# A change to a kernel

A Trainium2 kernel in raw Bass. Each change is traced through the code before it is run; then its result is given, and at the end why.

## The inputs

From the reference program:

~~~python
kernel_name = 'mk_gps_d1_gnn_r8_4f17bc'
~~~

The reference program's inputs, by name, type and shape:

~~~text
x: float32 [1250, 1024]
src: int32 [21250]
dst: int32 [21250]
L0_gnn_W: float32 [1024, 1024]
L0_gnn_b: float32 [1024]
L0_mix_Wq: float32 [1024, 1024]
L0_mix_bq: float32 [1024]
L0_mix_Wk: float32 [1024, 1024]
L0_mix_bk: float32 [1024]
L0_mix_Wv: float32 [1024, 1024]
L0_mix_bv: float32 [1024]
L0_mix_Wo: float32 [1024, 1024]
L0_mix_bo: float32 [1024]
L0_ffn_norm1_w: float32 [1024]
L0_ffn_norm2_w: float32 [1024]
L0_ffn_qkv_w: float32 [3072, 1024]
L0_ffn_qkv_b: float32 [3072]
L0_ffn_out_w: float32 [1024, 1024]
L0_ffn_out_b: float32 [1024]
L0_ffn_gate_w: float32 [8, 1024]
L0_ffn_w1: float32 [8, 256, 1024]
L0_ffn_b1: float32 [8, 256]
L0_ffn_w2: float32 [8, 256, 1024]
L0_ffn_b2: float32 [8, 256]
L0_ffn_w3: float32 [8, 1024, 256]
L0_ffn_b3: float32 [8, 1024]
~~~

## The kernel

This version passes the check below. Parts that the changes do not touch are left out, as marked.

~~~python
import numpy as np
import concourse.bass as bass
from concourse import mybir
from contextlib import ExitStack
F32 = mybir.dt.float32
F32R = mybir.dt.float32r
F16 = mybir.dt.float16
I32 = mybir.dt.int32
ALU = mybir.AluOpType
ACT = mybir.ActivationFunctionType
AX = mybir.AxisListType
N = 1250
D = 1024
TT, TP = 10, 125
# ... lines 15 to 18 left out
EXPERTS, HID = 8, 256
# ... lines 20 to 26 left out
def build(nc, io):
    ctx = ExitStack()
    with ctx:
# ... lines 30 to 65 left out
        def sem(name):
            name = before(name)[0]
            if name not in sems:
                sems[name] = ctx.enter_context(nc.semaphore(name))
            return sems[name]
        base = nc.sbuf_base + (-nc.sbuf_base) % 32
        A0 = base
# ... lines 73 to 78 left out
        def at(name, shape, dt, off):
            return nc.alloc_sbuf_tensor_at(name, shape, dt, offset=off, align_bytes=16)
# ... lines 81 to 92 left out
        PS = ctx.enter_context(nc.psum_tensor("products", [128, 2, 1536], F32))
        PX = ctx.enter_context(nc.psum_tensor("small_products", [128, 2, 512], F32))
# ... lines 95 to 99 left out
        L = [pair(f"slab{b}", 1280, L0 + 10240 * b) for b in range(2)]
        ident = const("ident", 128)
# ... lines 102 to 115 left out
        small = const("small", 8)
# ... lines 117 to 154 left out
        CTS = scratch("comb_cols", EXPERTS, N, F32)
        G = scratch_pair("g_cols", 2 * D, N)
        SORTED = scratch("sorted_rows", 128 * SC, 2)
        V, S, P, SP, TE = nc.vector, nc.scalar, nc.gpsimd, nc.sync, nc.tensor
        def wait(eng, name, value):
            if isinstance(value, int) and value <= 0:
                return
            eng.wait_ge(sem(name), before(name)[1] + value)
        def apart(eng):
            eng.sem_inc(sem("apart"), 1)
        def rounds(eng, n):
            yield 0
            with eng.Fori(1, n) as i:
                yield i
        def product(out, lhs, rhs, kts, kp, m, chunks, rw, lw=None, last=True, come=None):
            lw = lw or m
            first, ins = True, None
            for kt in range(kts):
                if come:
                    come(kt)
                for l, rs in ((lhs[0], (rhs[0], rhs[1])), (lhs[1], (rhs[0],))):
                    for r in rs:
                        for off, n in chunks:
                            end = kt == kts - 1 and l is lhs[1] and last
                            ins = TE.matmul(out[0:m, off:off + n], l[0:kp, kt * lw:kt * lw + m],
# ... lines 180 to 183 left out
        def enter(eng, ph):
            for name, value in ends[ph]:
                wait(eng, name, value)
# ... lines 187 to 206 left out
        def copy_words(eng, out, in_):
            ap = [v.bitcast(F32) if v.dtype == F32R else v for v in (out, in_)]
            return eng.dma_start(ap[0], ap[1])
# ... lines 210 to 215 left out
        def store_xnT(sp, t0, t1):
            wait(sp, "ln_rt", t1)
            for part in (0, 1):
                copy_words(sp, XNT[part].rearrange("(k p) c -> p k c", p=128)[:, :, t0 * TP:t1 * TP],
                             xnT[part][:, :].rearrange("p (k c) -> p k c", k=KT)[:, :, t0 * TP:t1 * TP])\
                    .then_inc(sem("xnT_stored"), 16)
        def fetch_raw(eng, ph, src, dst, pieces):
            per = pieces // 4
            for q in range(4):
                copy_words(eng, dst[2][:, q * per * D:(q + 1) * per * D].rearrange("p (k c) -> p k c", k=per),
                           src.rearrange("(k p) c -> p k c", p=128)[:, q * per:(q + 1) * per, :])\
                    .then_inc(sem(f"{ph}_rr{q}"), 16)
        def store_tile_pair(sp, dst, t, name):
            for part, buf in ((0, HI), (1, LO)):
                copy_words(sp, dst[part].rearrange("(k p) c -> p k c", p=128)[:, :, t * TP:(t + 1) * TP],
                             buf[:, 0:KT * TP].rearrange("p (k c) -> p k c", k=KT)).then_inc(sem(name), 16)
        def row_stream(sp, ph, load, rows_in, rows_out, first=None):
            def rows(s, c):
                copy_words(sp, T2[0:TP, 512 * c:512 * c + 512], rows_in[bass.ds(s * TP, TP), 512 * c:512 * c + 512])\
                    .then_inc(sem(f"{ph}_in{c}"), 16)
            def sums(s, c):
                copy_words(sp, rows_out[bass.ds(s * TP, TP), 512 * c:512 * c + 512], T1[0:TP, 512 * c:512 * c + 512])\
# ... lines 238 to 250 left out
            with sp.Fori(0, TT // 2 - 1) as i:
# ... lines 252 to 260 left out
        EX2 = A0 + 80000 - 16384
# ... lines 262 to 264 left out
        EX3 = A0 + 65536
# ... lines 266 to 269 left out
        SA = A0 + 65536 + 8192 + 512
# ... lines 271 to 279 left out
        assert SM + 320 <= A0 + 80000
# ... lines 281 to 292 left out
        AD = A0 + 50016 + (-(A0 + 50016)) % 32
# ... lines 294 to 300 left out
        q_st = [at(f"q_stack{b}", [128, N], F32R, A0 + 5024 * b) for b in range(2)]
        k_st = [[at(f"k_stack{b}{p}", [128, N], F32R, A0 + 5024 * (2 + 2 * b + p)) for p in range(2)] for b in range(2)]
        v_st = [at(f"v_stack{b}", [128, TT * 128], F32R, A0 + 5024 * 6 + 5120 * b) for b in range(2)]
        A1 = A0 + 5024 * 6 + 10240
# ... lines 305 to 316 left out
        combB = at("comb_bcast", [128, EXPERTS, N], F32, A0)
        combT = at("combT", [128, N], F32, A0 + 40032)
        logT = at("logitsT", [128, N], F32, A0 + 45056)
        lg = at("logits", [128, 8], F32, A0 + 50112)
        m8 = at("top8", [128, 8], F32, A0 + 50144)
        top_i = at("top_index", [128, 8], mybir.dt.uint32, A0 + 50176)
        top_f = at("top_index_f", [128, 8], F32, A0 + 50208)
        eight = at("expert_number", [128, 8], F32, A0 + 54608)
# ... lines 325 to 331 stand in the diff
        b3r = at("b3_rows", [128, D], F32, A0 + 131072 + 33024)
        assert A0 + 131072 + 33024 + 4096 <= RAW0
        NT = 2 * TT
        GROUPS = {"c": (8, 10), "b": (4, 8), "a": (0, 4)}
        def due(r, j):
            return j < NT and (j >= 0 or not isinstance(r, int))
        def windows(eng, window):
            for r in rounds(eng, HEADS // 2):
# ... lines 340 to 343 left out
        def group_bank(g, b, k):
            if g == "c":
                return PS[0:TP, b, 1250 + k * TP:1250 + k * TP + TP]
            return PX[0:TP, "ab".index(g), k * TP:k * TP + TP]
        def group_read(g, b):
            k0, k1 = GROUPS[g]
            v = PS[0:TP, b, 1250:1500] if g == "c" else PX[0:TP, "ab".index(g), 0:4 * TP]
# ... lines 351 to 356 left out
        def _(sp):
            def load_slab_raw(ph, src, s, b):
                copy_words(sp, RAW[:, b, :], src[s].rearrange("p k m -> p (k m)")).then_inc(sem(f"{ph}_raw{b}"), 16)
            def load_slab(ph, src, s, b, kts, kp, m):
                for part in (0, 1):
                    v = src[part].rearrange("(k p) c -> p k c", p=kp)[:, :, bass.ds(s * m, m)]
                    copy_words(sp, L[b][part][0:kp, 0:kts * m].rearrange("p (k c) -> p k c", k=kts), v)\
                        .then_inc(sem(f"{ph}_slab{b}"), 16)
            def stream(ph, n, load, store, chunks, used="_mm", ahead=None, late=None):
# ... lines 366 to 371 left out
                with sp.Fori(0, n // 2 - 1) as i:
# ... lines 373 to 385 left out
            def store_pair(ph, dst, rows, chunks, p):
                def go(s, c, h):
                    off, n = chunks[c]
                    for part, buf in ((0, HI), (1, LO)):
                        copy_words(sp, dst[part][bass.ds(s * rows, rows), off:off + n],
                                     buf[0:rows, 512 * h:512 * h + n]).then_inc(sem(f"{ph}_st{h}"), 16)
                return go
            for t, k in ((bq, "bq"), (bv, "bv"), (bqk, "bqk"), (b1, "b1"), (b2, "b2"), (n1w, "n1"), (n2w, "n2"),
                         (ident, "ident")):
                copy_words(sp, t[:, :], io[k]).then_inc(sem("consts"), 16)
            for t in range(TT + 2):
                if t < TT:
# ... lines 398 to 400 left out
                    copy_words(sp, [T1, T2][b][0:TP, :], io["x"][t * TP:(t + 1) * TP, :]).then_inc(sem(f"ln_x{b}"), 16)
# ... lines 402 to 419 left out
            def rows_resident(src, dst, t, name):
                for part in (0, 1):
                    cols = slice(t * D, t * D + D) if isinstance(t, int) else bass.ds(t * D, D)
                    copy_words(sp, dst[part][0:TP, cols], src[part][bass.ds(t * TP, TP), :]).then_inc(sem(name), 16)
# ... lines 424 to 426 left out
            copy_words(sp, bias_b[0:TP, :], io["bk"].partition_broadcast(TP)).then_inc(sem("k_bias"), 16)
            stream("q", 8, raw_q, store_pair("q", QT, 128, CH_N, 128), CH_N, "_split", lambda b: slab_k(b, b),
                   lambda: wait(sp, "xnT_stored", 64))
            for k, t in (("src", edge_src_i), ("dst", edge_dst_i)):
                copy_words(sp, t[0:TP, :], io[k].rearrange("(p c) -> p c", p=TP)).then_inc(sem("edges"), 16)
            copy_words(sp, below[:, :], io["below"]).then_inc(sem("edges"), 16)
            copy_words(sp, bias_a[0:TP, :], io["bg"].partition_broadcast(TP)).then_inc(sem("g_bias"), 16)
# ... lines 434 to 461 left out
            def mix_first():
                copy_words(sp, bias_a[0:TP, :], io["bo"].partition_broadcast(TP)).then_inc(sem("o_bias"), 16)
# ... lines 464 to 467 left out
            copy_words(sp, sorted_e[:, :, :].rearrange("p c e -> p (c e)"),
                       SORTED.rearrange("(p c) e -> p (c e)", p=128)).then_inc(sem("sorted_in"), 16)
            enter(sp, "deg")
            def rt_part(name, part, k0, k1, c0, c1):
                copy_words(sp, rT[part][:, :].rearrange("p (k c) -> p k c", k=KT)[:, k0:k1, c0:c1],
                           RT[part].rearrange("(k p) c -> p k c", p=128)[:, k0:k1, c0:c1]).then_inc(sem(name), 16)
            early = 7
            for t in range(TT + 2):
                if t < TT:
                    if t >= 1:
                        wait(sp, "gnn_x1", t)
                    copy_words(sp, T2[0:TP, :], ACC[t * TP:(t + 1) * TP, :]).then_inc(sem("gnn_acc"), 16)
# ... lines 480 to 485 left out
                    copy_words(sp, X1[t * TP:(t + 1) * TP, :], T1[0:TP, :]).then_inc(sem("gnn_sx"), 16)
# ... lines 487 to 498 left out
            for t, k in ((cosT, "cos"), (sinT, "sin")):
                copy_words(sp, t[:, :], io[k]).then_inc(sem("rope_tables"), 16)
# ... lines 501 to 504 left out
            copy_words(sp, bias_a[0:TP, :], io["bv2"].partition_broadcast(TP)).then_inc(sem("v2_bias"), 16)
            def store_v(s, c, h):
                for part, buf in ((0, HI), (1, LO)):
                    dst = VR.rearrange("t (h e d) -> t h e d", h=HEADS, e=2)[bass.ds(s * TP, TP), 8 * c:8 * c + 8, part, :]
                    copy_words(sp, dst, buf[0:TP, 512 * h:512 * h + 512].rearrange("t (h d) -> t h d", h=8))\
# ... lines 510 to 512 left out
            def load_head(h, b):
                for part in (0, 1):
                    half = slice(64 * part, 64 * part + 64)
                    copy_words(sp, q_st[b][half, :], QK[part][bass.ds(h * HD, HD), :]).then_inc(sem(f"head{b}"), 16)
                    for dup in (0, 1):
                        copy_words(sp, k_st[b][part][64 * dup:64 * dup + 64, :],
                                     QK[part][bass.ds(h * HD + D, HD), :]).then_inc(sem(f"head{b}"), 16)
                copy_words(sp, v_st[b][0:TP, :].rearrange("p (k c) -> p k c", k=TT),
                             VR.rearrange("(k p) c -> p k c", p=TP)[:, :, bass.ds(h * 128, 128)])\
                    .then_inc(sem(f"head{b}"), 16)
            def store_out(h, hb, g):
                pb = (hb * 5 + g) % 2
                wait(sp, "att_olo", h * 5 + g + 1)
                for part, buf in ((0, o_hi), (1, o_lo)):
                    copy_words(sp, AT[part][bass.ds(h * HD, HD), 250 * g:250 * g + 250],
# ... lines 528 to 530 left out
            with sp.Fori(0, HEADS // 2 - 1) as i:
# ... lines 532 to 542 left out
            copy_words(sp, bias_a2[0:TP, :], io["ob"].partition_broadcast(TP)).then_inc(sem("ob_bias"), 16)
            def load_x1(t):
                copy_words(sp, x_op[t % 2][0:TP, :], X1[t * TP:(t + 1) * TP, :]).then_inc(sem(f"op_x1{t % 2}"), 16)
            load_x1(0)
            for t in range(TT):
# ... lines 548 to 551 left out
                    if t >= 1:
                        wait(sp, "op_st", 16 * t)
                    load_x1(t + 1)
                wait(sp, "op_xy", t + 1)
                copy_words(sp, XY[t * TP:(t + 1) * TP, :], x_op[t % 2][0:TP, :]).then_inc(sem("op_st"), 16)
            copy_words(sp, RAW[:, 0, :], io["gate"].rearrange("p k m -> p (k m)")).then_inc(sem("gate_raw0"), 16)
# ... lines 558 to 569 stand in the diff
                    copy_words(sp, G[part][bass.ds(r * 128, 128), off:off + n],
                                 buf[:, 512 * h:512 * h + n]).then_inc(sem(f"ex_st{h}"), 16)
            def store_expert(e):
                for j in range(2):
# ... lines 574 to 584 stand in the diff
            for b in (0, 1):
                wait(sp, "ex_split", 4 * EXPERTS - 4 + b + 1)
                load_slab_raw("ex", io["W12"], 4 * EXPERTS - 4 + b + 2, b)
            store_expert(EXPERTS - 1)
            enter(sp, "ex")
            def load_g(s, b):
                for part in (0, 1):
                    copy_words(sp, LG[b][part][:, :].rearrange("p (k c) -> p k c", k=16),
                                 G[part].rearrange("(k p) c -> p k c", p=128)[:, :, bass.ds(s * TP, TP)])\
                        .then_inc(sem(f"w3_slab{b}"), 16)
                copy_words(sp, ct_tile[b][0:EXPERTS, 0:TP], CTS[:, bass.ds(s * TP, TP)]).then_inc(sem(f"w3_slab{b}"), 16)
# ... lines 596 to 602 left out
        def _(pool):
            def split_piece(ph, dst, j):
                cols = slice(j * D, (j + 1) * D) if isinstance(j, int) else bass.ds(j * D, D)
# ... lines 606 to 610 left out
            def split_slabs(ph, n, behind=None):
                for r in rounds(pool, n // 2):
# ... lines 613 to 645 left out
            def wv2_piece(r):
                if isinstance(r, int):
# ... lines 648 to 652 left out
            for r in rounds(pool, HEADS // 2):
                for j in range(2 * TT):
# ... lines 655 to 658 left out
                    P.tensor_scalar(prob[j % 4][0:TP, :], prob[j % 4][0:TP, :], rr[0:TP, b:b + 1], 1.0, ALU.mult, ALU.mult)\
                        .then_inc(sem("att_norm"), 1)
            enter(pool, "att")
            wait(pool, "op_mm", 10)
            P.iota(eight[:, :], [[1, 8]], base=0, channel_multiplier=0, allow_small_or_imprecise_dtypes=True)\
                .then_inc(sem("gate_iota"), 1)
            wait(pool, "gate_raw0", 16)
            P.tensor_copy(L[0][0][:, 0:1024], RAW[:, 0, :]).then_inc(sem("gate_sh"), 1)
# ... lines 667 to 673 stand in the diff
                        wait(pool, f"ex_raw{b}", 32 * r + 16 * j + 16)
                        wait(pool, "ex_mm", 4 * r + 2 * j + b - 1)
                        apart(pool)
                        P.tensor_copy(L[b][0][:, 0:1024], RAW[:, b, :]).then_inc(sem("ex_sh"), 1)
                        wait(pool, "ex_sh", 4 * r + 2 * j + b + 1)
                        P.tensor_tensor(L[b][1][:, 0:1024], RAW[:, b, :], L[b][0][:, 0:1024].bitcast(F32),
                                        ALU.subtract).then_inc(sem("ex_split"), 1)
            enter(pool, "ex")
            pool.dma_start(b3r[0:EXPERTS, :], io["b3"]).then_inc(sem("b3_in"), 16)
        @block.tensor
        def _(pe):
            def slabs(ph, n, slab_unit, kts, kp, m, rhs, rw, chunks, per_ev, ev, split, prev=None, come=None, after_first=None):
                for r in rounds(pe, n // 2):
                    for b in (0, 1):
# ... lines 688 to 692 left out
                        start = isinstance(r, int)
                        if prev and start:
                            wait(pe, prev[0], prev[1] - (1 - b) * prev[2])
                        ins = product(PS[:, b, :], L[b], rhs, kts, kp, m, chunks, rw,
                                      come=come if start and b == 0 else None)
                        ins.then_inc(sem(ph + "_mm"), 1)
# ... lines 699 to 705 left out
            def transposes(ph, src, t):
                wait(pe, ph + "_nb", t + 1)
                wait(pe, ph + "_tv", t)
                for f in range(KT):
                    ins = TE.transpose(PX[:, f // 4, (f % 4) * TP:(f % 4) * TP + TP],
                                       src[0:TP, f * 128:f * 128 + 128], ident[0:TP, 0:TP])
                ins.then_inc(sem(ph + "_tr"), 1)
# ... lines 713 to 716 left out
            def sort_sums():
                wait(pe, "edges", 48)
                wait(pe, "sort_tile_n", 1)
                TE.matmul(PX[0:TP, 0, 0:TT], below[0:TP, 0:TP], tile_n[0:TP, :], start=True, stop=True)
                TE.matmul(PX[0:TP, 1, 0:TT], ones_r[0:TP, 0:TP].bitcast(F32), tile_n[0:TP, :], start=True, stop=True)\
# ... lines 722 to 728 left out
            for off, n in CH_D:
                for kt in range(TT):
                    for part in (0, 1):
                        ins = TE.matmul(PS[:, 0, off:off + n], ones_r[0:TP, :], kres[part][0:TP, kt * D + off:kt * D + off + n],
                                        start=kt == 0 and part == 0, stop=kt == TT - 1 and part == 1)
            ins.then_inc(sem("ks_mm"), 1)
# ... lines 735 to 737 left out
            for f in range(KT):
                ins = TE.transpose(PX[:, f // 4, (f % 4) * 128:(f % 4) * 128 + 128], ksb[:, f * 128:f * 128 + 128],
                                   ident[:, :])
            ins.then_inc(sem("ks_tr"), 1)
# ... lines 742 to 744 left out
            for r in rounds(pe, TT // 2):
                for b in (0, 1):
                    wait(pe, f"mix_slab{b}", 32 * r + 32)
                    wait(pe, "mix_v", 2 * (2 * r + b - 1))
                    for kt in range(KT):
                        for n3, (l, rk) in enumerate(((0, ksT_hi), (0, ksT_lo), (1, ksT_hi))):
                            TE.matmul(PS[0:TP, b, 1024:1026], L[b][l][:, kt * TP:kt * TP + TP], rk[:, 2 * kt:2 * kt + 2],
# ... lines 752 to 754 left out
            for r in rounds(pe, GRANULES // 2):
                for b in (0, 1):
                    wait(pe, "adj_ev", 2 * r + b - 1)
                    for k in range(GC):
# ... lines 759 to 761 left out
                        for off, n in CH_N:
                            ins = TE.matmul(PS[0:TP, b, off:off + n], oh_dst[:, k, 0:TP], oh_src[:, k, off:off + n],
                                            start=k == 0, stop=k == GC - 1)
                        ins.then_inc(sem("oh_used"), 1)
            enter(pe, "adj")
            wait(pe, "count_sum", TT - 1)
            for i in range(TT):
                ins = TE.matmul(PX[0:TP, 0, 2 * i:2 * i + 2], count_sum[0:TP, i * TP:i * TP + TP], ones2[0:TP, :],
                                start=True, stop=True)
            ins.then_inc(sem("deg_mm"), 1)
# ... lines 772 to 790 left out
            def scores(r, j):
# ... lines 792 to 798 left out
                for part in (0, 1):
                    for off, w in CH_N:
                        ins = TE.matmul(PS[0:TP, b, off:off + w], q_st[hb][:, j % TT * TP:j % TT * TP + TP],
                                        k_st[hb][part][:, off:off + w], start=part == 0, stop=part == 1)
                ins.then_inc(sem("att_sc"), 1)
            def transpose_probs(r, j, g):
# ... lines 805 to 812 left out
                for k in range(k0, k1):
                    ins = TE.transpose(group_bank(g, b, k - k0), prob[j % 4][0:TP, k * TP:k * TP + TP], ident[0:TP, 0:TP])
                ins.then_inc(sem("att_tr" + g), 1)
            def values(r, j):
# ... lines 817 to 821 left out
                for k in range(TT):
                    for part in (0, 1):
                        ins = TE.matmul(PX[:, 0, 0:250], v_st[hb][0:TP, k * 128:k * 128 + 128],
                                        pT[pb][part][0:TP, k * 250:k * 250 + 250],
                                        start=k == 0 and part == 0, stop=k == TT - 1 and part == 1)
                ins.then_inc(sem("att_pv"), 1)
# ... lines 828 to 842 left out
                    wait(pe, f"op_slab{b}", 32 * (t // 2 + 1))
                    wait(pe, "op_y", t - 1)
                    product(PS[:, b, :], L[b], wo2, KT, 128, TP, CH_D, D,
                            come=made("op_res", 1) if t == 0 else None).then_inc(sem("op_mm"), 1)
                if t >= 2:
                    transposes("op", nb13[t % 2], t - 2)
# ... lines 849 to 868 stand in the diff
                for b in (0, 1):
                    wait(pe, f"w3_slab{b}", 48 * r + 48)
                    wait(pe, "w3_v", 2 * (2 * r + b - 1))
                    product(PS[:, b, :], LG[b], w3, 2 * KT, 128, TP, CH_D, D, last=False,
                            come=made("w3_res", 1) if isinstance(r, int) and b == 0 else None)
                    for off, n in CH_D:
                        ins = TE.matmul(PS[0:TP, b, off:off + n], ct_tile[b][0:EXPERTS, 0:TP],
                                        b3r[0:EXPERTS, off:off + n], start=False, stop=True)
                    ins.then_inc(sem("w3_mm"), 1)
        @block.scalar
        def _(act):
            def stage_hi(ph, n, chunks, src):
                per = len(chunks)
                for r in rounds(act, n // 2):
                    for b in (0, 1):
                        for c in range(per):
# ... lines 885 to 890 left out
                            S.copy(HI[0:rows, 512 * h:512 * h + w], src[0:rows, 512 * h:512 * h + w])\
                                .then_inc(sem(ph + "_hi"), 1)
            def resident_raw_hi(ph, dst, pieces):
                for j in range(pieces):
                    wait(act, f"{ph}_rr{4 * j // pieces}", 16)
                    cols = slice(j * D, (j + 1) * D)
                    S.copy(dst[0][:, cols], dst[2][:, cols]).then_inc(sem(ph + "_rh"), 1)
            for t in range(TT + 1):
                if t < TT:
                    wait(act, "ln_var", t + 1)
                    S.activation(rstd[0:TP, :], small[0:TP, 0:1], ACT.Sqrt).then_inc(sem("ln_sd"), 1)
                if t >= 1:
# ... lines 903 to 905 left out
                    S.copy(ln_stage[u % 2][0][0:TP, :], nb[u % 2][0:TP, :]).then_inc(sem("ln_hi"), 1)
                    wait(act, "ln_tv", u + 1)
                    S.copy(xnT[0][:, :].rearrange("p (k c) -> p k c", k=KT)[:, :, u * TP:(u + 1) * TP],
                           tv[:, :].rearrange("p (k c) -> p k c", k=KT)).then_inc(sem("ln_nh"), 1)
            enter(act, "ln")
            def stage_elu(ph, n, chunks, rows):
                per = len(chunks)
                for r in rounds(act, n // 2):
                    for b in (0, 1):
                        for c in range(per):
# ... lines 916 to 920 left out
                            S.activation(T2[0:rows, cols], T2[0:rows, cols], ACT.Exp).then_inc(sem(ph + "_e"), 1)
                            wait(act, ph + "_val", g + 1)
                            wait(act, f"{ph}_st{h}", 32 * (r * per + q // 2))
                            S.copy(HI[0:rows, cols], T1[0:rows, cols]).then_inc(sem(ph + "_hi"), 1)
# ... lines 925 to 930 left out
            def resident_hi(ph, dst):
                for r in rounds(act, 4):
                    for b in (0, 1):
                        wait(act, ph + "_mm", 2 * r + b + 1)
                        for c, (off, w) in enumerate(CH_D):
                            S.copy(dst[0][:, bass.ds(r * (2 * D) + (b * D + off), w)], PS[:, b, off:off + w])\
# ... lines 937 to 946 left out
            for r in rounds(act, GRANULES // 2):
                for b in (0, 1):
# ... lines 949 to 952 left out
                    S.activation(distance[:, :], iota[:, :], ACT.Abs, bias=neg_src[:, bass.ds(GC * g + GC - 1, 1)])\
                        .then_inc(sem("oh_distance"), 1)
                    wait(act, "oh_distance", g + 1)
                    S.activation(oh_src[:, GC - 1, :], distance[:, :], ACT.Relu, bias=ones2[:, 0:1], scale=-1.0)\
                        .then_inc(sem("oh_by_act"), 1)
            wait(act, "deg_mm", 1)
            S.activation(dis[0:TP, :], PX[0:TP, 0, 0:2 * TT].rearrange("p (t e) -> p t e", e=2)[:, :, 0],
# ... lines 960 to 962 left out
            def gnn_slab(t):
                b = t % 2
                wait(act, "gnn_mm", t - 1)
                S.copy(L[b][0][0:TP, 0:TT * TP].rearrange("p (k c) -> p k c", k=TT),
                       cv[0:TP, :, t * TP:t * TP + TP]).then_inc(sem("gnn_sh"), 1)
            gnn_slab(0)
            for t in range(TT + 2):
                if t + 1 < TT:
                    gnn_slab(t + 1)
                if t < TT:
                    wait(act, "gnn_var", t + 1)
                    S.activation(rstd[0:TP, :], small[0:TP, 0:1], ACT.Sqrt).then_inc(sem("gnn_sd"), 1)
                    wait(act, "gnn_u", t + 1)
                    wait(act, "gnn_tr", t - 1)
                    S.activation(nb9[t % 2][0:TP, :], u9[0:TP, :], ACT.Square, accum_out=small[0:TP, 2:3])\
                        .then_inc(sem("gnn_sq"), 1)
                    wait(act, "gnn_ms", t + 1)
                    S.activation(small[0:TP, 4:5], small[0:TP, 3:4], ACT.Sqrt).then_inc(sem("gnn_rsd"), 1)
                if t >= 2:
                    wait(act, "gnn_tv", t - 1)
                    wait(act, "gnn_st", 32 * (t - 2))
                    S.copy(HI[:, 0:KT * TP], tv9[:, :]).then_inc(sem("gnn_nh"), 1)
            enter(act, "gnn")
            wait(act, "consts", 128)
            for r in rounds(act, 8):
                for b in (0, 1):
                    for c, (off, w) in enumerate(CH_N):
# ... lines 990 to 996 left out
                        S.activation(T1[:, cols], PS[:, b, off:off + w], ACT.Identity,
                                     bias=bqk[:, bass.ds(2 * r + b, 1)]).then_inc(sem("qk_psf"), 1)
                        wait(act, "qk_psf", g + 1)
                        for k in range(4):
                            o = k + 1 if k % 2 == 0 else k - 1
                            ins = S.copy(T3[32 * k:32 * k + 32, cols], T1[32 * o:32 * o + 32, cols])
                        ins.then_inc(sem("qk_rot"), 1)
                        wait(act, "qk_val", g + 1)
                        wait(act, f"qk_st{h}", 32 * (r * 3 + q // 2))
                        S.copy(HI[:, cols], T2[:, cols]).then_inc(sem("qk_hi"), 1)
# ... lines 1007 to 1009 left out
            def exponentials(r, j):
# ... lines 1011 to 1016 left out
                S.activation(prob[j % 4][0:TP, :], PS[0:TP, b, 0:N], ACT.Exp, bias=nmx[0:TP, b:b + 1],
                             scale=HD ** -0.5, accum_out=rs[0:TP, b:b + 1]).then_inc(sem("att_exp"), 1)
            def upper_part(r, j, g):
# ... lines 1020 to 1025 left out
                S.copy(pT_part(j // 2 % 2, 0, g, j), group_read(g, j % 2)).then_inc(sem("att_hi" + g), 1)
            def output_copy(r, j):
# ... lines 1028 to 1032 left out
                S.copy(o_tmp[0:64, 250 * pb:250 * pb + 250], PX[64:128, 0, 0:250]).then_inc(sem("att_oc"), 1)
            def output_hi(r, j):
# ... lines 1035 to 1040 left out
                S.copy(o_hi[0:64, oc], o_sum[0:64, oc]).then_inc(sem("att_ohi"), 1)
# ... lines 1042 to 1055 left out
            for t in range(TT + 2):
                if t < TT:
                    wait(act, "op_y", t + 1)
                    wait(act, "op_tr", t - 1)
                    S.activation(nb13[t % 2][0:TP, :], T1[0:TP, :], ACT.Square, accum_out=small[0:TP, 2:3])\
                        .then_inc(sem("op_sq"), 1)
                    wait(act, "op_ms", t + 1)
                    S.activation(small[0:TP, 4:5], small[0:TP, 3:4], ACT.Sqrt).then_inc(sem("op_rsd"), 1)
                if t >= 2:
                    wait(act, "op_tv", t - 1)
                    S.copy(zT[0][:, :].rearrange("p (k c) -> p k c", k=KT)[:, :, (t - 2) * TP:(t - 1) * TP],
                           tv13[:, :].rearrange("p (k c) -> p k c", k=KT)).then_inc(sem("op_nh"), 1)
            enter(act, "op")
            wait(act, "gate_mm", 1)
            S.copy(logT[0:8, :], PS[0:8, 0, 0:N]).then_inc(sem("gate_log"), 1)
# ... lines 1071 to 1078 stand in the diff
                    wait(act, "ex_mm", 4 * r + 2 * j + 1)
                    wait(act, "ex_b", 6 * r + 3 * (j - 1))
                    apart(act)
                    for off, w in CH_N:
                        S.activation(silu[j][:, off:off + w], PS[:, 0, off:off + w], ACT.Silu,
                                     bias=b1[:, bass.ds(2 * r + j, 1)]).then_inc(sem("ex_a"), 1)
                    for c, (off, w) in enumerate(CH_N):
# ... lines 1086 to 1090 left out
                        S.copy(HI[:, cols], T2[:, cols]).then_inc(sem("ex_hi"), 1)
# ... lines 1092 to 1094 left out
        def _(dve):
# ... lines 1096 to 1108 left out
            def stats(ph, t, src):
# ... lines 1110 to 1114 left out
                V.tensor_scalar(small[0:TP, 0:1], mv[0:TP, 1:2], LN_EPS, None, ALU.add).then_inc(sem(ph + "_var"), 1)
                wait(dve, ph + "_sd", t + 1)
                V.reciprocal(small[0:TP, 1:2], rstd[0:TP, :]).then_inc(sem(ph + "_rc"), 1)
                wait(dve, ph + "_rc", t + 1)
            def ln_tail(t):
# ... lines 1120 to 1124 left out
                px = PX[:, :, 0:4 * TP]
# ... lines 1126 to 1132 left out
            for t in range(TT + 1):
                if t < TT:
# ... lines 1135 to 1138 left out
                    V.tensor_scalar(nb[b][0:TP, :], src[0:TP, :], mv[0:TP, 0:1], small[0:TP, 1:2], ALU.subtract, ALU.mult)\
# ... lines 1140 to 1143 left out
            def elu(ph, n, chunks, rows, first):
                per = len(chunks)
                for r in rounds(dve, n // 2):
# ... lines 1147 to 1176 left out
            for b in range(1, TT):
                ins = V.tensor_scalar(reached[0:TP, b, :], edge_dst[0:TP, :], float(b * TP), None, ALU.is_ge)
            ins.then_inc(sem("sort_step"), 1)
            wait(dve, "sort_step", 2)
            V.tensor_tensor(member[0:TP, :, :], reached[0:TP, 0:TT, :], reached[0:TP, 1:TT + 1, :], P_SUB)
            V.reduce_sum(edge_tile[0:TP, :], reached[0:TP, 1:TT, :].rearrange("p b c -> p c b"), AX.X)\
# ... lines 1183 to 1207 left out
            V.scalar_tensor_tensor(tile_off[0:TP, :], gran_start[0:TP, :], float(GRANULE), PX[0:TP, 0, 0:TT],
                                   ALU.mult, ALU.add).then_inc(sem("sort_step"), 1)
# ... lines 1210 to 1213 left out
            for b in range(TT):
                ins = V.scalar_tensor_tensor(place[0:TP, b, :], rank[0:TP, b, :], tile_off[0:TP, b:b + 1],
                                             member[0:TP, b, :], ALU.add, ALU.mult)
            ins.then_inc(sem("sort_step"), 1)
# ... lines 1218 to 1239 left out
            V.tensor_scalar(gran_at[0:1, :], gran_no[0:1, :], float(N), None, ALU.mult).then_inc(sem("sort_ready"), 1)
# ... lines 1241 to 1280 left out
            def m2_first(r, b, off, w, cols):
                V.scalar_tensor_tensor(T1[:, cols], ksb[:, off:off + w], bv[:, bass.ds(2 * r + b, 1)],
                                       PS[:, b, off:off + w], ALU.mult, ALU.add).then_inc(sem("m2_val"), 1)
# ... lines 1284 to 1297 left out
            for r in rounds(dve, TT // 2):
                for b in (0, 1):
                    wait(dve, "mix_mm", 2 * r + b + 1)
                    V.reciprocal(zr[0:TP, b:b + 1], PS[0:TP, b, 1024:1025]).then_inc(sem("mix_z"), 1)
                    for c in (0, 1):
# ... lines 1303 to 1309 left out
                        V.scalar_tensor_tensor(T1[0:TP, cols], PS[0:TP, b, cols], zr[0:TP, b:b + 1], T1[0:TP, cols],
                                               ALU.mult, ALU.add).then_inc(sem("mix_v"), 1)
# ... lines 1312 to 1314 left out
            V.tensor_scalar(neg_src[:, :], sorted_e[:, :, 0], -1.0, None, ALU.mult).then_inc(sem("neg_src"), 1)
# ... lines 1316 to 1339 left out
            for j in range(TT):
                ins = V.tensor_tensor(counts[0:TP, j, j * TP:(j + 1) * TP], counts[0:TP, j, j * TP:(j + 1) * TP],
                                      ident[0:TP, 0:TP], ALU.add)
            ins.then_inc(sem("loops_in"), 1)
# ... lines 1344 to 1351 left out
            for j in range(TT):
                ins = V.tensor_scalar(counts[0:TP, j, :], counts[0:TP, j, :], dis[0:TP, j:j + 1], None, ALU.mult)
            ins.then_inc(sem("deg_scaled"), 1)
# ... lines 1355 to 1362 left out
            def rms(ph, t, src, dst):
# ... lines 1364 to 1367 left out
                V.reciprocal(small[0:TP, 5:6], small[0:TP, 4:5]).then_inc(sem(ph + "_rmsr"), 1)
                wait(dve, ph + "_rmsr", t + 1)
                V.tensor_scalar(dst[0:TP, :], src[0:TP, :], small[0:TP, 5:6], None, ALU.mult).then_inc(sem(ph + "_nb"), 1)
            def weighted(ph, t, w, dst):
                wait(dve, ph + "_tr", t + 1)
                wait(dve, ph + "_rt", t)
                V.tensor_tensor(dst[:, :].rearrange("p (a k c) -> p a k c", a=2, k=4),
                                PX[:, :, 0:4 * TP].rearrange("p a (k c) -> p a k c", k=4),
                                w[:, :].rearrange("p (a k) -> p a k", a=2).unsqueeze(3).broadcast_to([128, 2, 4, TP]),
                                ALU.mult).then_inc(sem(ph + "_tv"), 1)
            gnn_slab(0)
            for t in range(TT + 2):
                if t + 1 < TT:
                    gnn_slab(t + 1)
                if t < TT:
# ... lines 1383 to 1386 left out
                    V.scalar_tensor_tensor(T1[0:TP, :], PS[0:TP, b, 0:D], dis[0:TP, t:t + 1], T2[0:TP, :],
                                           ALU.mult, ALU.add).then_inc(sem("gnn_x1"), 1)
# ... lines 1389 to 1402 left out
            for r in rounds(dve, 8):
                for b in (0, 1):
                    for c, (off, w) in enumerate(CH_N):
# ... lines 1406 to 1409 left out
                        V.tensor_tensor(T2[:, cols], T1[:, cols], cosT[:, off:off + w], ALU.mult).then_inc(sem("qk_c"), 1)
                        wait(dve, "qk_rot", g + 1)
                        V.tensor_tensor(T3[:, cols], T3[:, cols], sinT[:, off:off + w], ALU.mult).then_inc(sem("qk_s"), 1)
# ... lines 1413 to 1420 left out
            def row_max(r, j):
# ... lines 1422 to 1425 left out
                V.reduce_max(mx[0:TP, b:b + 1], PS[0:TP, b, 0:N], AX.X).then_inc(sem("att_mx"), 1)
                wait(dve, "att_mx", n + 1)
                V.tensor_scalar(nmx[0:TP, b:b + 1], mx[0:TP, b:b + 1], -(HD ** -0.5), None, ALU.mult)\
# ... lines 1429 to 1436 left out
            def output_sum(r, j):
# ... lines 1438 to 1442 left out
                V.tensor_tensor(o_sum[0:64, oc], PX[0:64, 0, 0:250], o_tmp[0:64, oc], ALU.add)\
# ... lines 1444 to 1476 left out
            for t in range(TT + 2):
                if t < TT:
# ... lines 1479 to 1481 left out
                    V.tensor_scalar(T1[0:TP, :], x_op[b][0:TP, :], mean_all[0:TP, t:t + 1], rstd_all[0:TP, t:t + 1],
                                    ALU.subtract, ALU.mult).then_inc(sem("op_u"), 1)
# ... lines 1484 to 1494 left out
                    tile = slice((t - 2) * TP, (t - 1) * TP)
                    V.tensor_tensor(zT[1][:, :].rearrange("p (k c) -> p k c", k=KT)[:, :, tile],
                                    tv13[:, :].rearrange("p (k c) -> p k c", k=KT),
                                    zT[0][:, :].rearrange("p (k c) -> p k c", k=KT)[:, :, tile].bitcast(F32), P_SUB)\
                        .then_inc(sem("op_rt"), 1)
# ... lines 1500 to 1508 stand in the diff
                V.tensor_scalar(nm1[0:TP, 0:1], m8[0:TP, 0:1], -1.0, None, ALU.mult).then_inc(sem("gate_top"), 1)
                V.max_index(top_i[0:TP, :], m8[0:TP, :], lg[0:TP, :]).then_inc(sem("gate_c"), 1)
                wait(dve, "gate_c", 8 * t + 2)
                V.tensor_copy(top_f[0:TP, :], top_i[0:TP, :]).then_inc(sem("gate_c"), 1)
                wait(dve, "gate_c", 8 * t + 3)
                V.tensor_scalar(mask[0:TP, :], eight[0:TP, :], top_f[0:TP, 0:1], None, ALU.is_equal).then_inc(sem("gate_c"), 1)
                wait(dve, "gate_c", 8 * t + 4)
                V.scalar_tensor_tensor(mask[0:TP, :], eight[0:TP, :], top_f[0:TP, 1:2], mask[0:TP, :],
# ... lines 1517 to 1532 stand in the diff
                        q = 3 * j + c
                        g = r * 6 + q
                        cols = slice(512 * (q % 2), 512 * (q % 2) + w)
                        if c == 0:
                            wait(dve, "ex_mm", 4 * r + 2 * j + 2)
                        wait(dve, "ex_a", g + 1)
                        V.scalar_tensor_tensor(T2[:, cols], PS[:, 1, off:off + w], b2[:, bass.ds(2 * r + j, 1)],
# ... lines 1540 to 1545 stand in the diff
                        stage_lo("ex", r, 3, q, g, T2, cols, 128)
            enter(dve, "ex")
            resident_raw_lo("w3", w3, 16)
            for r in rounds(dve, TT // 2):
                for b in (0, 1):
                    wait(dve, "w3_mm", 2 * r + b + 1)
# ... lines 1552 to 1556 left out
def _shape_constants():
# ... lines 1558 to 1561 left out
    return {"below": below, "cos": np.cos(angle).astype(np.float32), "sin": (sign * np.sin(angle)).astype(np.float32),
            "ident": np.eye(128, dtype=np.float32)}
def kernel(x, src, dst, L0_gnn_W, L0_gnn_b, L0_mix_Wq, L0_mix_bq, L0_mix_Wk, L0_mix_bk, L0_mix_Wv, L0_mix_bv,
# ... lines 1565 to 1574 left out
    w12 = w12.reshape(EXPERTS, 2, 2, 128, KT, 128).transpose(0, 2, 1, 5, 4, 3).reshape(4 * EXPERTS, 128, KT, 128)
    gate = np.tile(np.asarray(L0_ffn_gate_w).T, (1, 128 // EXPERTS))
    qkv_w, qkv_b = np.asarray(L0_ffn_qkv_w), np.asarray(L0_ffn_qkv_b)
    arrays = {
# ... lines 1579 to 1581 left out
        "Wo2": np.asarray(L0_ffn_out_w).T, "gate": gate.reshape(KT, 128, 128).transpose(1, 0, 2), "W12": w12,
        "W3": np.asarray(L0_ffn_w3).transpose(0, 2, 1).reshape(EXPERTS * HID, D),
# ... lines 1584 to 1597 left out
~~~

## The check

Each version is built for the chip and then run in the instruction-level simulator with its race detector on. The run must end, and the outputs must be finite and agree with the reference within bounds. A version can fail by a data race, a semaphore race, a deadlock, NaN or inf, wrong values, a read of memory that it has not written, or a refusal by the build. The simulator fills memory that was never written with NaN and refuses most reads of bytes that still belong to an earlier tile.

## Change 1, to the kernel above

~~~diff
--- before.py
+++ after.py
@@ -325,7 +325,7 @@
         mask = at("mask", [128, 8], F32, A0 + 50240)
         ex8 = at("exp8", [128, 8], F32, A0 + 50272)
         nm1 = at("neg_top", [128, 8], F32, A0 + 50304)
-        comb = at("comb", [128, 8], F32, A0 + 50336 + 4096)
+        comb = at("comb", [128, TT, 8], F32, A0 + 50336)
         silu = [at(f"silu{j}", [128, N], F32, A0 + 54656 + 5024 * j) for j in range(2)]
         LG = [pair(f"gslab{b}", 16 * TP, A0 + 131072 + 16000 * b) for b in range(2)]
         ct_tile = [at(f"ct_tile{b}", [128, 128], F32, A0 + 131072 + 32000 + 512 * b) for b in range(2)]
@@ -558,12 +558,13 @@
             load_slab_raw("ex", io["W12"], 1, 1)
             wait(sp, "gate_split", 1)
             load_slab_raw("ex", io["W12"], 0, 0)
-            wait(sp, "gate_ct", TT)
-            copy_words(sp, CTS, combT[0:EXPERTS, :]).then_inc(sem("gate_st"), 16)
-            wait(sp, "gate_st", 16)
-            for e in range(EXPERTS):
-                copy_words(sp, combB[:, e, :], CTS[e:e + 1, :].rearrange("a c -> (a c)").partition_broadcast(128))\
-                    .then_inc(sem("comb_in"), 16)
+            def spread_comb():
+                wait(sp, "gate_ct", TT)
+                copy_words(sp, CTS, combT[0:EXPERTS, :]).then_inc(sem("gate_st"), 16)
+                wait(sp, "gate_st", 16)
+                for e in range(EXPERTS):
+                    copy_words(sp, combB[:, e, :], CTS[e:e + 1, :].rearrange("a c -> (a c)").partition_broadcast(128))\
+                        .then_inc(sem("comb_in" if e else "comb_first"), 16)
             def store_g(r, c, h):
                 off, n = CH_N[c]
                 for part, buf in ((0, HI), (1, LO)):
@@ -574,11 +575,13 @@
                     for c in range(3):
                         wait(sp, "ex_lo", e * 6 + 3 * j + c + 1)
                         store_g(2 * e + j, c, (3 * j + c) % 2)
-            with sp.Fori(0, EXPERTS - 1) as e:
+            for e in rounds(sp, EXPERTS - 1):
                 for j in range(2):
                     for b in (0, 1):
                         wait(sp, "ex_split", e * 4 + 2 * j + b + 1)
                         load_slab_raw("ex", io["W12"], e * 4 + 2 * j + b + 2, b)
+                    if isinstance(e, int) and j == 0:
+                        spread_comb()
                     for c in range(3):
                         wait(sp, "ex_lo", e * 6 + 3 * j + c + 1)
                         store_g(2 * e + j, c, (3 * j + c) % 2)
@@ -667,7 +670,7 @@
             wait(pool, "gate_sh", 1)
             P.tensor_tensor(L[0][1][:, 0:1024], RAW[:, 0, :], L[0][0][:, 0:1024].bitcast(F32),
                             ALU.subtract).then_inc(sem("gate_split"), 1)
-            enter(pool, "gate")
+            wait(pool, "gate_mm", 1)
             for r in rounds(pool, EXPERTS):
                 for j in range(2):
                     for b in (0, 1):
@@ -849,20 +852,24 @@
             enter(pe, "op")
             wait(pe, "gate_split", 1)
             product(PS[:, 0, :], L[0], zT, KT, 128, 128, CH_N, N).then_inc(sem("gate_mm"), 1)
+            wait(pe, "gate_log", 1)
             for t in range(TT):
-                wait(pe, "gate_log", 1)
-                wait(pe, "gate_lg", t)
-                TE.transpose(PX[0:TP, 0, 0:8], logT[0:8, t * TP:t * TP + TP], ident[0:8, 0:8]).then_inc(sem("gate_tr"), 1)
-                wait(pe, "gate_comb", t + 1)
-                wait(pe, "gate_ct", t)
-                TE.transpose(PX[0:8, 1, 0:TP], comb[0:TP, :], ident[0:TP, 0:TP]).then_inc(sem("gate_tc"), 1)
-            wait(pe, "gate_ct", TT)
+                ins = TE.transpose(PX[0:TP, 0, 8 * t:8 * t + 8], logT[0:8, t * TP:t * TP + TP], ident[0:8, 0:8])
+            ins.then_inc(sem("gate_tr"), 1)
+            def comb_columns():
+                for t in range(TT):
+                    wait(pe, "gate_comb", t + 1)
+                    wait(pe, "gate_ct", t - 3)
+                    TE.transpose(PX[0:8, 1, t % 4 * TP:t % 4 * TP + TP], comb[0:TP, t, :], ident[0:TP, 0:TP])\
+                        .then_inc(sem("gate_tc"), 1)
             for r in rounds(pe, EXPERTS):
                 for j in range(2):
                     for b in (0, 1):
                         wait(pe, "ex_split", 4 * r + 2 * j + b + 1)
                         wait(pe, ("ex_a", "ex_b")[b], 3 * (2 * r + j))
                         product(PS[:, b, :], L[b], zT, KT, 128, 128, CH_N, N).then_inc(sem("ex_mm"), 1)
+                    if isinstance(r, int) and j == 0:
+                        comb_columns()
             enter(pe, "ex")
             wait(pe, "b3_in", 16)
             for r in rounds(pe, TT // 2):
@@ -1071,8 +1078,9 @@
             for t in range(TT):
                 wait(act, "gate_top", t + 1)
                 S.activation(ex8[0:TP, :], lg[0:TP, :], ACT.Exp, bias=nm1[0:TP, 0:1]).then_inc(sem("gate_e8"), 1)
+            for t in range(TT):
                 wait(act, "gate_tc", t + 1)
-                S.copy(combT[0:8, t * TP:t * TP + TP], PX[0:8, 1, 0:TP]).then_inc(sem("gate_ct"), 1)
+                S.copy(combT[0:8, t * TP:t * TP + TP], PX[0:8, 1, t % 4 * TP:t % 4 * TP + TP]).then_inc(sem("gate_ct"), 1)
             enter(act, "op")
             for r in rounds(act, EXPERTS):
                 for j in range(2):
@@ -1500,9 +1508,9 @@
             enter(dve, "op")
             wait(dve, "gate_iota", 1)
             for t in range(TT):
-                wait(dve, "gate_tr", t + 1)
+                wait(dve, "gate_tr", 1)
                 wait(dve, "gate_e8", t)
-                V.tensor_copy(lg[0:TP, :], PX[0:TP, 0, 0:8]).then_inc(sem("gate_lg"), 1)
+                V.tensor_copy(lg[0:TP, :], PX[0:TP, 0, 8 * t:8 * t + 8]).then_inc(sem("gate_lg"), 1)
                 wait(dve, "gate_lg", t + 1)
                 V.max(m8[0:TP, :], lg[0:TP, :]).then_inc(sem("gate_c"), 1)
                 wait(dve, "gate_c", 8 * t + 1)
@@ -1517,16 +1525,13 @@
                                        ALU.is_equal, ALU.add).then_inc(sem("gate_c"), 1)
                 wait(dve, "gate_c", 8 * t + 5)
                 wait(dve, "gate_e8", t + 1)
-                V.tensor_tensor(comb[0:TP, :], ex8[0:TP, :], mask[0:TP, :], ALU.mult).then_inc(sem("gate_c"), 1)
+                V.tensor_tensor(comb[0:TP, t, :], ex8[0:TP, :], mask[0:TP, :], ALU.mult).then_inc(sem("gate_c"), 1)
                 wait(dve, "gate_c", 8 * t + 6)
-                V.reduce_sum(small[0:TP, 0:1], comb[0:TP, :], AX.X).then_inc(sem("gate_c"), 1)
+                V.reduce_sum(small[0:TP, 0:1], comb[0:TP, t, :], AX.X).then_inc(sem("gate_c"), 1)
                 wait(dve, "gate_c", 8 * t + 7)
                 V.reciprocal(small[0:TP, 1:2], small[0:TP, 0:1]).then_inc(sem("gate_c"), 1)
                 wait(dve, "gate_c", 8 * t + 8)
-                V.tensor_scalar(comb[0:TP, :], comb[0:TP, :], small[0:TP, 1:2], None, ALU.mult).then_inc(sem("gate_comb"), 1)
-                wait(dve, "gate_tc", t + 1)
-            enter(dve, "gate")
-            wait(dve, "comb_in", 16 * EXPERTS)
+                V.tensor_scalar(comb[0:TP, t, :], comb[0:TP, t, :], small[0:TP, 1:2], None, ALU.mult).then_inc(sem("gate_comb"), 1)
             for r in rounds(dve, EXPERTS):
                 for j in range(2):
                     for c, (off, w) in enumerate(CH_N):
@@ -1540,6 +1545,11 @@
                                                silu[j][:, off:off + w],
                                                ALU.add, ALU.mult).then_inc(sem("ex_b"), 1)
                         wait(dve, "ex_b", g + 1)
+                        if q == 0:
+                            if isinstance(r, int):
+                                wait(dve, "comb_first", 16)
+                            else:
+                                wait(dve, "comb_in", 16 * (EXPERTS - 1))
                         V.tensor_tensor(T2[:, cols], T2[:, cols], combB[:, r, off:off + w], ALU.mult)\
                             .then_inc(sem("ex_val"), 1)
                         wait(dve, "ex_val", g + 1)
~~~

### Trace

1. The diff, hunk by hunk.
- `comb` becomes [128, TT, 8] fp32 at A0+50336, one row block per tile.
- SP: the CTS store and the `combB` broadcasts move into `spread_comb()`; expert 0 increments `comb_first`, experts 1 to 7 `comb_in`.
- SP: the expert loop becomes `rounds(sp, EXPERTS - 1)`; `spread_comb()` runs at e=0, j=0 after the two slab loads.
- Pool: `enter(pool, "gate")` becomes `wait(pool, "gate_mm", 1)`.
- PE: ten logit transposes go to `PX[0:TP, 0, 8t:8t+8]` with one `gate_tr` increment; the comb transposes move into `comb_columns()`, writing `PX[0:8, 1, t%4*TP:...]` under `gate_comb` t+1 and `gate_ct` t-3, issued after the first two expert products; `wait(pe, "gate_ct", TT)` goes.
- ACT: the exp loop and the combT copy loop are split; the copy reads `PX[0:8, 1, t%4*TP:...]`.
- DVE: waits for `gate_tr` 1, reads `PX[0:TP, 0, 8t:8t+8]`.
- DVE: `comb[0:TP, t, :]`; `wait gate_tc`, `enter(dve, "gate")` and `wait comb_in 128` go.
- DVE: at q==0, waits `comb_first` 16 (r=0) or `comb_in` 112 (later r).

2. Space of `comb`. It takes 10×8×4 = 320 bytes, A0+50336 to A0+50656. `nm1` ends at 50304+32 = 50336 and `eight` starts at 54608. No printed gate tensor lies between, so the new place is free among the gate names. Each `comb[:, t, :]` is written by the DVE `tensor_tensor` before the `reduce_sum` (wait `gate_c` 8t+6) and before PE reads it (wait `gate_comb` t+1).

3. Logit transposes in PX bank 0. PX is [128, 2, 512] fp32, so index 0 and index 1 are one 2 KiB bank each. Columns run 0..7 for t=0 and 72..79 for t=9, inside the bank. All ten are issued after `gate_log` 1; the single `gate_tr` increment sits on the last. The Trainium skill, "TensorE: Matmul & The Clock Gate", states that matmuls start and end in program order, so the last increment covers the ten. DVE reads only after `gate_tr` 1, and PE writes nothing more into that bank in this phase. The increment count fell from 10 to 1, and the only printed waiter now asks for 1. `ends["gate"]` is left out; both printed `enter(..., "gate")` calls are removed.

4. DVE gate loop without `wait gate_tc`. `lg` at trip t is rewritten after `gate_e8` t, which is ACT's read of the previous `lg` done. ACT writes `ex8` at trip t after `gate_top` t+1; DVE issues that increment after waiting `gate_c` 8(t-1)+6, the completion of its `ex8` read. `small[:, 1:2]` is rewritten at trip t+1 many waited DVE instructions after the read at trip t. The removed `gate_tc` wait protected the single `comb`; separate blocks make it unnecessary.

5. Pool without `enter(pool, "gate")`. Slab 0 overwrites `L[0]`, which the gate product reads; `gate_mm` 1 orders that. `RAW[:, 0]` is reloaded after `gate_split` 1 on SP. `L[1]` was last read in the "op" phase, and PE passes `enter(pe, "op")` before the gate product, so `gate_mm` orders that too. Closed by `wait(pool, "gate_mm", 1)`.

6. First expert products earlier on PE. `PS[:, 0, :]` is read by ACT's `logT` copy; PE waits `gate_log` 1 before the transposes that precede the expert loop, so the write follows the read. `PS[:, 1, :]` was last used in "op", behind `enter(pe, "op")`.

7. Is there a cycle of waits? PE: products r=0, j=0 need `ex_split` 1, 2, which need `ex_raw0`/`ex_raw1` 16, loaded before the SP loop. `comb_columns()` needs `gate_comb` (DVE, needing ACT's exps, which need only `gate_top`) and `gate_ct` t-3 (ACT copies, after all exps). SP: waits `ex_split` 1, 2, loads slabs 2, 3, then waits `gate_ct` 10, reachable since ACT copies precede its Silu loop. DVE at r=0, q=0 waits `comb_first`, issued before SP waits `ex_lo`. No cycle. `comb_in` gets 7×16 = 112, equal to the wait; `comb_first` gets 16. `combB` (A0 to A0+40000) is written after `gate_ct` 10, as before; `combB[:, 0]` is read after `comb_first`, the others after `comb_in` 112.

8. Comb transposes in PX bank 1. Slots are columns 0-124, 125-249, 250-374, 375-499, all in one bank, all on partitions 0..7, quadrant 0. Slot reuse by address: t=4 writes slot 0 after `gate_ct` 1, the copy of t=0; t=9 writes slot 1 after `gate_ct` 6, the copy of t=5. By address the reuse is ordered.

9. Is the bank ordered as well? PE transpose t=1 waits `gate_comb` 2 and `gate_ct` -2, which `wait` skips since the value is not positive. ACT's copy of t=0 waits only `gate_tc` 1. So the ACT read of columns 0-124 is released by the end of transpose 0, and the PE write to columns 125-249 by `gate_comb` 2. Does `gate_comb` 2 order them? It comes from DVE, which depends on ACT's exps, all issued before the copies, not on any copy. Middle trip: transpose t=5 waits `gate_ct` 2 while copies t=2, 3, 4 may still be reading. Last: transpose t=9 waits `gate_ct` 6 while copies 6, 7, 8 are open. The old code had `wait(pe, "gate_ct", t)`, which finished copy t-1 before transpose t, and the copy waited for its transpose: strict alternation on the bank. The Trainium skill, "PSUM — Partial Sum Buffer", states that a TensorE write and a ScalarE read on the same bank and quadrant at once collide even on disjoint columns, raising an error and giving the reader wrong data, and that PSUM must be guarded by bank and quadrant. Since ACT runs its copies only after the tenth exp, while PE may run up to four transposes ahead, copy and transpose are also close in time. This pair has no order: a PSUM bank conflict.

10. Remaining places. The removed `wait(pe, "gate_ct", TT)` kept expert products after the copies; those products write PS, other banks than PX bank 1. `rounds` yields int 0 then a loop index from 1 to 6, covering the same seven experts; the index expressions are unchanged. The transposes' operands stay fp32, SBUF in and PSUM out, legal for TensorE.

11. Weighing. Counts, slots, SBUF layout and the wait graph close. The fault found is the unordered TensorE write and ScalarE read of PX bank 1, quadrant 0, first possible between transpose t=1 and the copy of t=0, and present on every later trip. Nothing earlier fails in the printed lines. The forecast is a data race reported as a PSUM bank conflict; a pass remains possible only if the detector judges PSUM by bytes rather than by bank.

Verdict before the run: it fails with a data race (chance of passing: 27 in 100).

### Result

The version failed with a data race.

~~~text
PsumBankConflict: PSUM bank conflict (core 0): Activation READ(small_products) and the earlier PE WRITE(small_products) both use PSUM bank 7, partitions 0-31, and nothing orders them: the earlier instruction is PE instruction #11530 and engine Activation is only synchronized with PE instructions through #11527.
Prior Instruction I-8599 :  PE Matmult wait:S[gate_comb]>=4 out=[dt.float32@small_products_set+887:[[1024, 8], [1, 125]]] in=[dt.float32@ident_58_set:[[128, 125], [1, 125]], dt.float32@comb_198_set+24:[[80, 125], [1, 8]]] start_tensor_calc=True stop_tensor_calc=True is_transpose=True tile_size=(128, 32) tile_position=(0, 0)  update:S[gate_tc]++1
Current Instruction I-11235 : ACT TensorCopy wait:S[gate_tc]>=1 out=[dt.float32@combT_188_set:[[1250, 8], [1, 125]]] in=[dt.float32@small_products_set+512:[[1024, 8], [1, 125]]]  update:S[gate_ct]++1
~~~

## Trying a fix

Step 9 found it: PE #11530, waiting `gate_comb` 4, is transpose t=3 at column 375; ACT's copy of t=0, waiting `gate_tc` 1, knows PE through #11527, transpose t=0. Both use bank 7, partitions 0-31. `wait(pe, "gate_ct", t - 3)` must become `t`.

~~~diff
--- before.py
+++ after.py
@@ -860,5 +860,5 @@
                 for t in range(TT):
                     wait(pe, "gate_comb", t + 1)
-                    wait(pe, "gate_ct", t - 3)
+                    wait(pe, "gate_ct", t)
                     TE.transpose(PX[0:8, 1, t % 4 * TP:t % 4 * TP + TP], comb[0:TP, t, :], ident[0:TP, 0:TP])\
                         .then_inc(sem("gate_tc"), 1)
~~~

Transpose t now follows copy t-1, and copy t follows transpose t, so every pair on the bank is ordered. No cycle arises: the ten exps need only DVE, which no longer waits for `gate_tc`, and `gate_ct` still reaches 10 for SP. Space and counts stay. The remaining risk is a hidden second fault in the moved broadcasts, the Pool wait or the removed gate waits, partly resting on left-out lines; a pass is more likely. Chance of passing: 84 in 100.

The patched version passed the check.

The run confirms that `wait(pe, "gate_ct", t)` closes the bank conflict and that no second fault stops this check; the patched version was not run on a chip. It cures the fault and gives up the run-ahead: transpose t follows copy t-1, so the four slots of `t % 4` no longer serve a purpose. The first try's "must become `t`" is too strong, since putting neighbouring trips in different banks, with waits to match, would also do.

## Why change 1 failed

The rule comes from the Trainium skill, "PSUM — Partial Sum Buffer", and the message agrees: two engines must not touch one bank and quadrant unordered, whatever the columns. A chip can be harmed too: an overlap in time raises a collision error and the reader mostly gets wrong data. Before the change, `wait(pe, "gate_ct", t)` kept each transpose behind the previous copy, and `wait(act, "gate_tc", t + 1)` kept each copy behind its own transpose.

The trace in hindsight. The forecast before the run was right, and step 9 decided it. The trace named transpose t=1 first; the message names t=3 against the same copy, the same missing order. The result settles the doubt in step 11: the detector does not judge PSUM by bytes alone. Step 9's remark that PE may run ahead is borne out, since the message gives the later transpose as the earlier instruction. Steps 3, 5 and 6 rested in part on left-out lines, among them `ends`. The pass of the patched version shows that they hid no fault that this check reports.

To carry over. When a change lets TensorE run ahead of a ScalarE or VectorE reader by rotating column slots in PSUM, check whether the slots share a bank and quadrant. If they do, each write needs an order against every open read of that bank and quadrant, not only against the reader of its own slot. The same holds for any two different engines among TensorE, ScalarE and VectorE on one bank and quadrant, and for reads as well as writes.
